# A change to a kernel

A Trainium2 kernel in raw Bass. Each change is traced through the code before it is run; then its result is given, and at the end why.

## The inputs

From the reference program:

~~~python
kernel_name = 'mk_prb_d1_jaxref_r8_7e4c6c'
~~~

The reference program's inputs, by name, type and shape:

~~~text
L0_attn_hidden_states: float32 [4, 1024, 128]
L0_attn_Wq: float32 [1024, 128]
L0_attn_Wk: float32 [1024, 128]
L0_attn_Wv: float32 [1024, 128]
L0_attn_Wa: float32 [16, 128]
L0_attn_ba: float32 [16]
L0_attn_Wb: float32 [16, 128]
L0_attn_bb: float32 [16]
L0_attn_conv_q_w: float32 [1024, 1, 4]
L0_attn_conv_q_b: float32 [1024]
L0_attn_conv_k_w: float32 [1024, 1, 4]
L0_attn_conv_k_b: float32 [1024]
L0_attn_conv_v_w: float32 [1024, 1, 4]
L0_attn_conv_v_b: float32 [1024]
L0_attn_Wg: float32 [1024, 128]
L0_attn_bg: float32 [1024]
L0_attn_Wo: float32 [128, 1024]
L0_ffn_gate_w: float32 [128, 8]
L0_ffn_gate_b: float32 [8]
L0_ffn_w1: float32 [8, 128, 512]
L0_ffn_b1: float32 [8, 512]
L0_ffn_w2: float32 [8, 512, 128]
L0_ffn_b2: float32 [8, 128]
~~~

## The kernel

This version passes the check below. Parts that the changes do not touch are left out, as marked.

~~~python
from contextlib import ExitStack
import concourse.bass as bass
from concourse import mybir
F32 = mybir.dt.float32
ALU = mybir.AluOpType
ACT = mybir.ActivationFunctionType
AX = mybir.AxisListType
B, T, D = 4, 1024, 128
H, DH = 16, 64
C = H * DH
TAPS = 4
E, FF = 8, 512
P = 128
S = B * T
NT = S // P
GT = 512 // P
NG = NT // GT
HP = C // P
KF = FF // P
CAPACITY = int(1.25 * S / E)
LN_EPS = 1e-5
NORM_EPS = 1e-12
CLIP = 5.0
# ... lines 24 to 29 stand in the diff
    def on(self, ins):
        ins.then_inc(self.sem, self.step)
        self.n += self.step
# ... lines 33 to 44 stand in the diff
        gate_w = sb("gate_w", [P, E])
        gate_b = sb("gate_b", [1, E])
        ones = sb("ones", [P, P])
# ... lines 48 to 54 left out
        prob = sb("prob", [P, NT, E])
# ... lines 56 to 58 left out
        chosen = sb("chosen", [P, NT, E])
        count = sb("count", [P, NT, E])
        total = sb("total", [P, NT, E])
        before = sb("before", [P, NT, E])
        x_in, small_in, ab_out = sem("x_in"), sem("small_in"), sem("ab_out")
        consts, var_ready, std_ready = sem("consts"), sem("var_ready"), sem("std_ready")
        xn_ready, xT_ps, xT_ready = sem("xn_ready"), sem("xT_ps"), sem("xT_ready")
        logit_ps, logit_max, prob_ready = sem("logit_ps"), sem("logit_max"), sem("prob_ready")
# ... lines 67 to 72 stand in the diff
        block = c2.enter_context(nc.Block())
        x_tiles = x.rearrange("b (n p) d -> p (b n) d", p=P)
        @block.sync
        def _(sp):
            for g in range(NG):
                sp.dma_start(res[:, g * GT:(g + 1) * GT, :], x_tiles[:, g * GT:(g + 1) * GT, :]).then_inc(x_in, 16)
                sp.wait_ge(x_in, 16 * (g + 1))
            sp.dma_start(gate_w[:], dram["gate_w"]).then_inc(small_in, 16)
            sp.dma_start(gate_b[:], dram["gate_b"].rearrange("(a e) -> a e", a=1)).then_inc(small_in, 16)
            sp.dma_start(w_ab[:, 0:H], dram["WaT"]).then_inc(small_in, 16)
            sp.dma_start(w_ab[:, H:2 * H], dram["WbT"]).then_inc(small_in, 16)
            sp.dma_start(b_ab[0:H, :], dram["ba"].rearrange("(h a) -> h a", a=1)).then_inc(small_in, 16)
# ... lines 85 to 90 stand in the diff
        @block.gpsimd
        def _(pool):
            chain = Tally(pool_chain)
            chain.on(nc.gpsimd.memset(ident[:], 0.0))
            chain.on(nc.gpsimd.memset(upto[:], 1.0))
            nc.gpsimd.memset(ones[:], 1.0).then_inc(consts, 1)
            chain.wait(pool)
            nc.gpsimd.affine_select(out=ident[:], in_=ident[:], compare_op=ALU.not_equal, fill=1.0, base=0,
                                    pattern=[[-1, P]], channel_multiplier=1).then_inc(consts, 1)
# ... lines 100 to 105 stand in the diff
            for n in range(NT):
                if n % GT == 0:
                    dve.wait_ge(x_in, 16 * (n // GT + 1))
                chain.on(nc.vector.bn_stats(stats[:, n, :], res[:, n, :]))
# ... lines 110 to 113 left out
            nc.vector.tensor_scalar(rstd[:], meanvar[:, :, 1], LN_EPS, None, ALU.add).then_inc(var_ready, 1)
# ... lines 115 to 117 left out
            for n in range(NT):
                nc.vector.tensor_scalar(xn[:, n, :], res[:, n, :], meanvar[:, n, 0:1], rstd[:, n:n + 1],
                                        ALU.subtract, ALU.mult).then_inc(xn_ready, 1)
            dve.wait_ge(gate_ps, 1)
            for i in range(2):
                half = slice(i * NT // 2, (i + 1) * NT // 2)
# ... lines 124 to 126 left out
                nc.vector.tensor_tensor(decay_x[:, half, :], raw, softplus[:, half, :], ALU.subtract).then_inc(clamped, 1)
# ... lines 128 to 154 left out
            nc.vector.tensor_scalar(chosen[:], place[:].rearrange("p e n -> p n e"), 1.5, None,
                                    ALU.is_lt).then_inc(chosen_ready, 1)
# ... lines 157 to 166 left out
            chain.on(nc.vector.tensor_copy(total[:], ps[7][:, NT * E:2 * NT * E].rearrange("p (n e) -> p n e", e=E)))
            chain.on(nc.vector.memset(before[:, 0, :], 0.0))
            chain.wait(dve)
            for n in range(1, NT):
                chain.on(nc.vector.tensor_tensor(before[:, n, :], before[:, n - 1, :], total[:, n - 1, :], ALU.add))
# ... lines 172 to 180 stand in the diff
            act.wait_ge(var_ready, 1)
            nc.scalar.activation(rstd[:], rstd[:], ACT.Sqrt).then_inc(std_ready, 1)
            for g in range(NG):
                act.wait_ge(xT_ps, g + 1)
                nc.scalar.activation(xT[:, g * 512:(g + 1) * 512], ps[g % 4][:], ACT.Copy).then_inc(xT_ready, 1)
            act.wait_ge(clamped, 2)
            for i in range(2):
                half = slice(i * NT // 2, (i + 1) * NT // 2)
# ... lines 189 to 193 left out
            nc.scalar.activation(softplus[:], softplus[:], ACT.Ln, bias=1.0).then_inc(softplus_ready, 1)
# ... lines 195 to 197 left out
            nc.scalar.activation(prob[:], prob[:], ACT.Exp).then_inc(prob_ready, 1)
            for g in range(NG):
                act.wait_ge(ab_ps, g + 1)
                nc.scalar.activation(ab[:, g * 512:(g + 1) * 512], ps[4 + g % 2][0:2 * H, :], ACT.Sigmoid,
                                     bias=b_ab[:]).then_inc(ab_ready, 1)
        @block.tensor
        def _(pe):
# ... lines 205 to 213 left out
            for n in range(NT):
                if n % GT == 0:
                    pe.wait_ge(xT_ready, n // GT + 1)
# ... lines 217 to 220 left out
            pe.wait_ge(xT_ready, NG)
# ... lines 222 to 229 left out
            for g in range(NG):
                if g >= 2:
                    pe.wait_ge(ab_ready, g - 1)
                nc.tensor.matmul(ps[4 + g % 2][0:2 * H, :], w_ab[:], xT[:, g * 512:(g + 1) * 512],
                                 start=True, stop=True).then_inc(ab_ps, 1)
            pe.wait_ge(chosen_ready, 1)
# ... lines 236 to 289 stand in the diff
    with ExitStack() as c2:
        def sb(name, shape):
            return c2.enter_context(nc.sbuf_tensor(name, shape, F32))
        sem = lambda name: ctx.enter_context(nc.semaphore(name))
        w = sb("w_qkv", [P, 3, P])
        taps = sb("taps", [P, HP, 3, TAPS])
        bias = sb("conv_bias", [P, HP, 3])
# ... lines 297 to 301 left out
        w_in, taps_in = [sem(f"w_in{a}") for a in range(3)], sem("taps_in")
        proj_ps, pre_ready, conv_ready = sem("proj_ps"), sem("pre_ready"), sem("conv_ready")
        conv_chain, qkv_ready = sem("conv_chain"), sem("qkv_ready")
        stored = [sem(f"stored{i}") for i in range(NBUF)]
        taps_now, bias_ready, first_tap, pads, apart = sem("taps_now"), sem("bias_ready"), sem("first_tap"), sem("pads"), sem("apart")
        block = c2.enter_context(nc.Block())
        names = ("q", "k", "v")
        @block.sync
        def _(sp):
            with nc.allow_non_contiguous_dma("taps and biases are small"):
                for a, name in enumerate(names):
                    sp.dma_start(taps[:, :, a, :], dram["conv_%s_w" % name].rearrange("(h p) o k -> p h (o k)", p=P)).then_inc(taps_in, 16)
                    sp.dma_start(bias[:, :, a], dram["conv_%s_b" % name].rearrange("(h p) -> p h", p=P)).then_inc(taps_in, 16)
            with nc.sync.Fori(0, HP) as hp:
                for i in range(STEPS):
                    a, b = divmod(i, B)
                    sp.wait_ge(qkv_ready, hp * STEPS + i + 1 + 2)
                    sp.dma_start(dram["qkv"][a, bass.ts(hp, P), b * T:(b + 1) * T], act_out[:, i % NBUF, :]).then_inc(stored[i % NBUF], 16)
            for i in range(NBUF):
                sp.wait_ge(stored[i], HP * (STEPS // NBUF) * 16 + 16)
        @block.gpsimd
        def _(pool):
            pool.sem_inc(proj_ps, 2 * STEPS)
            with nc.gpsimd.Fori(0, HP) as hp:
                for a, name in enumerate(names):
                    pool.wait_ge(proj_ps, hp * (2 * STEPS) + 2 * B * (a + 1))
                    pool.sem_inc(apart, 1)
                    pool.dma_start(w[:, a, :], dram["W%sT" % name][:, bass.ts(hp, P)]).then_inc(w_in[a], 16)
        @block.tensor
        def _(pe):
            pe.sem_inc(pre_ready, 4)
            with nc.tensor.Fori(0, HP) as hp:
                for i in range(STEPS):
                    a, b = divmod(i, B)
                    if b == 0:
                        pe.wait_ge(w_in[a], hp * 16 + 16)
                    pe.wait_ge(pre_ready, hp * (2 * STEPS) + 2 * i + 2)
                    for half in range(2):
                        ins = nc.tensor.matmul(ps[4 * (i % 2) + half][:], w[:, a, :],
                                               xT[:, b * T + half * 512:b * T + (half + 1) * 512], start=True, stop=True)
                        ins.then_inc(proj_ps, 1)
        @block.scalar
        def _(act):
# ... lines 345 to 348 left out
            with nc.scalar.Fori(0, HP) as hp:
                for i in range(STEPS + 1):
# ... lines 351 to 361 left out
                    if i:
# ... lines 363 to 365 left out
                        act.wait_ge(stored[o % NBUF], (hp * (STEPS // NBUF) + o // NBUF) * 16 + 16)
                        nc.scalar.activation(act_out[:, o % NBUF, :], conv[:, o % 2, :], ACT.Silu,
                                             bias=bias_now[:, o // B:o // B + 1]).then_inc(qkv_ready, 1)
        @block.vector
        def _(dve):
# ... lines 371 to 373 left out
            with nc.vector.Fori(0, HP) as hp:
                dve.wait_ge(conv_ready, hp * STEPS + 2)
                nc.vector.tensor_copy(tap_now[:], taps[:, bass.ds(hp, 1), :, :].rearrange("p o a k -> p (o a) k")).then_inc(taps_now, 1)
                for i in range(STEPS):
                    a = i // B
                    dve.wait_ge(first_tap, hp * STEPS + i + 1)
                    for j in range(1, TAPS):
                        if i == 0 and j == TAPS - 1:
                            dve.wait_ge(qkv_ready, hp * STEPS + 2)
                            nc.vector.tensor_copy(bias_now[:], bias[:, bass.ds(hp, 1), :].rearrange("p o a -> p (o a)")).then_inc(bias_ready, 1)
                        if j > 1:
                            dve.wait_ge(conv_chain, hp * (STEPS * (TAPS - 2)) + i * (TAPS - 2) + j - 1)
                        nc.vector.scalar_tensor_tensor(out=conv[:, i % 2, :], in0=pre[:, i % 2, j:j + T],
# ... lines 387 to 393 stand in the diff
    W = 32
# ... lines 395 to 402 stand in the diff
               diag_out=2 * 16 * R, diag_in=16, inv_chain=2 * (W - 1) + 1, inv_ready=1, inv_out=32, ring_in0=16 * R * CH // 2,
# ... lines 404 to 411 stand in the diff
        sems = {name: ctx.enter_context(nc.semaphore("c_" + name)) for name in PER}
        sem = lambda name: ctx.enter_context(nc.semaphore(name))
# ... lines 414 to 430 left out
        prod = sb("x_prod", [P, W, W])
        ring = sb("ring", [P, 2, 2, M4, P])
# ... lines 433 to 443 stand in the diff
        st_g = sb("st_g", [P, 2, P])
        r = sb("r", [P, M4, DH])
# ... lines 446 to 449 left out
        ones = sb("ones2", [P, P])
        free = prod[:].rearrange("p a b -> p (a b)")
        scr = xb[:, 1, :, :].rearrange("p s t -> p (s t)")[:, 0:512]
        setup, setup2, setup3, fin, fin_ps = sem("c_setup"), sem("c_setup2"), sem("c_setup3"), sem("c_fin"), sem("c_fin_ps")
        apart = sem("c_apart")
        push_ps, push_rows_ready, push_out, span_in, span_chain = [
            sem(n) for n in ("c_push_ps", "c_push_rows", "c_push_out", "c_span_in", "c_span_chain")]
        log_decay, beta, neg_cumlog = gates
        block = c2.enter_context(nc.Block())
# ... lines 459 to 469 left out
        class At:
            def __init__(self, eng, n):
                self.eng, self.n = eng, n
            def wait(self, name, count):
                self.eng.wait_ge(sems[name], self.n * PER[name] + (PER[name] + count))
                if self.eng is nc.sync:
                    self.apart()
            def apart(self):
                self.eng.sem_inc(apart, 1)
            def inc(self, ins, name, by=1):
                ins.then_inc(sems[name], by)
# ... lines 481 to 483 left out
        def _(sp):
            for name in PER:
                sp.sem_inc(sems[name], PER[name])
            with units(nc.sync) as hp:
                with nc.sync.Fori(0, 2) as bp:
                    e = At(sp, hp * 2 + bp)
                    rows, cols = bass.ts(hp, P), bass.ts(bp, 2 * T)
                    e.wait("qk_ps", 0)
# ... lines 492 to 500 stand in the diff
                        for i in range(R):
                            d = slice(i * W, (i + 1) * W)
# ... lines 503 to 518 left out
            sp.wait_ge(sems["y_out"], (UNITS + 1) * 32)
            sp.wait_ge(push_rows_ready, NG)
# ... lines 521 to 523 left out
            for half in range(2):
                past = BACK if half else 0
                for b in range(B):
                    rows = slice((half * B + b) * H, (half * B + b + 1) * H)
# ... lines 528 to 531 left out
        def _(pe):
            pe.wait_ge(setup, 7)
            pe.wait_ge(setup3, 2)
            mm = nc.tensor.matmul
            def front(e):
# ... lines 537 to 547 left out
                for c in range(CH + 1):
                    if c < CH:
                        e.wait("gam_ready", c - 2)
# ... lines 551 to 554 left out
                    if c >= 1:
                        e.wait("g_ready", c)
                        e.inc(mm(cum_ps[(c - 1) % 3], ident_bf[:], mask_bf[:], start=False, stop=True, skip_group_check=True), "mask_ps")
                        o = c - 1
                        e.wait("m_ready", o - 1)
# ... lines 560 to 590 stand in the diff
                e.wait("m32_ready", c + 1)
                e.wait("ring_in%d" % (c % 2), 16 * R * (c // 2 + 1))
                e.wait("w32_ready", c)
                for m in range(M4):
                    last = mm(ps[0][:, m * P:(m + 1) * P], m32[:, c % 2, m, :], ring[:, c % 2, 1, m, :], start=True, stop=True)
# ... lines 596 to 637 left out
            def chain_s(e, c):
                e.wait("uc_ready", c + 1)
                e.wait("y_ready", c)
# ... lines 641 to 644 left out
            def chain_y(e, c):
                e.wait("s_ready", c + 1)
                e.wait("p_ready", c + 1)
                for b in range(2):
                    mm(ps[6][:, b * P:(b + 1) * P], st[:, c % 2, b, :], qg[:, c, b, :], start=True, stop=False, skip_group_check=True)
                    for h in range(2):
                        m = 2 * b + h
                        last = mm(ps[6][heads[h], b * P:(b + 1) * P], u[:, m, :], pT[:, c % 2, m, :], start=False, stop=True,
                                  skip_group_check=True)
                e.inc(last, "y_ps")
            with units(nc.tensor) as hp:
# ... lines 656 to 662 stand in the diff
                    ahead_d(e, 0)
                    for c in range(CH):
                        chain_z0(e, c)
# ... lines 666 to 676 left out
            for n in range(NT):
                if n == 0:
                    pe.wait_ge(sems["push_ready"], UNITS + 1)
                    pe.wait_ge(sems["s_ready"], (UNITS + 1) * CH)
                    pe.wait_ge(sems["y_ready"], (UNITS + 1) * CH)
# ... lines 682 to 687 left out
        def _(act):
            fn = nc.scalar.activation
            act.wait_ge(setup, 7)
            with units(nc.scalar) as hp:
                with nc.scalar.Fori(0, 2) as bp:
# ... lines 693 to 705 left out
                    for c in range(CH + 1):
# ... lines 707 to 717 left out
                        e.wait("mask_ps", c)
                        for m in range(M4):
# ... lines 720 to 736 stand in the diff
                        for i in (0, 64):
                            last = fn(m32[i:i + 32, c % 2, :, i + 32:i + 64], neg_m[i:i + 32, of(c), i + 32:i + 64], ACT.Copy)
# ... lines 739 to 776 left out
        def _(pool):
# ... lines 778 to 813 left out
        def _(dve):
# ... lines 815 to 819 left out
            with units(nc.vector) as hp:
                with nc.vector.Fori(0, 2) as bp:
# ... lines 822 to 824 left out
                    def link(ins):
                        n[0] += 1
                        e.inc(ins, "vec_chain")
                        e.wait("vec_chain", n[0])
                    e.wait("m_ready", 0)
                    e.wait("gam_ready", 0)
                    for dst, src in ((la, log_decay), (bt, beta), (ng, neg_cumlog)):
# ... lines 832 to 842 stand in the diff
                        e.wait("kv_tok", c + 1)
                        e.inc(d.tensor_reduce(kmax[:, of(c)], tok[:, c, 0, :, :].rearrange("p b (h j) -> p (b h) j", h=2), AX.X, ALU.max,
# ... lines 845 to 854 left out
                    for c in range(CH):
                        e.wait("kk_ps", c + 1)
                        e.wait("gam_ready", c + 1)
# ... lines 858 to 868 left out
                    for s in range(W - 2, -1, -1):
                        w = W - 1 - s
                        e.inc(d.tensor_tensor(prod[:, 0:w, 0:w], xb[:, 1, s + 1:W, s + 1:W],
                                              diag[:, s:s + 1, s + 1:W].broadcast_to([P, w, w]), ALU.mult), "inv_chain")
                        i += 1
                        e.wait("inv_chain", i)
                        e.inc(d.tensor_reduce(xb[:, 1, s + 1:W, s], prod[:, 0:w, 0:w], AX.X, ALU.add), "inv_chain")
# ... lines 876 to 889 stand in the diff
                        e.inc(d.tensor_tensor(by_bh(pT[:, c % 2, :, :]), qk_pair, by_bh(gam[:, of(c), :]), ALU.mult), "p_ready")
                    def inverse(c):
                        e.wait("x32_ps", c + 1)
                        e.wait("z_ps", c - 1)
# ... lines 894 to 900 left out
                    e.wait("inv_chain", i + 1)
# ... lines 902 to 904 left out
                    for c in range(CH):
                        e.wait("z0_ps", c + 1)
                        e.wait("z_ps", c)
# ... lines 908 to 937 left out
                    e.inc(d.tensor_tensor(view, by_cbh(umax), by_cbh(kmax), ALU.mult), "push_ready")
# ... lines 939 to 949 left out
            push_now, keep = span[:, 0, :], span[:, 1, :]
            keep_next = xb[:, 0, :, :].rearrange("p s t -> p (s t)")[:, 0:W2]
            back = 1
            while back < BACK:
# ... lines 954 to 959 left out
                keep, keep_next = keep_next, keep
# ... lines 961 to 973 left out
def replay(nc, ctx, dram, tag=""):
    HALF = DH // 2
    TB = 32
    NB = T // TB
    G = B * H
    with ExitStack() as c2:
        def sb(name, shape):
            return c2.enter_context(nc.sbuf_tensor(name + tag, shape, F32))
        sem = lambda name: ctx.enter_context(nc.semaphore(name + tag))
# ... lines 983 to 996 left out
        y_out = [sem(f"y_out{i}") for i in range(2)]
        y_ready, chain_s, state_ready, qprod_ready = sem("y_ready"), sem("step_chain"), sem("state_ready"), sem("qprod_ready")
        LOADS = 2 * B * 3
        block = c2.enter_context(nc.Block())
        rows = lambda half, b: slice(half * G + b * H, half * G + (b + 1) * H)
        @block.sync
        def _(sp):
# ... lines 1004 to 1020 left out
        def _(pe):
            pe.nop()
        @block.gpsimd
        def _(pool):
            with nc.gpsimd.Fori(0, NB // 2) as it:
                for t in range(2 * TB):
                    par, tt = divmod(t, TB)
                    pool.wait_ge(state_ready, it * (2 * TB) + t + 1)
                    nc.gpsimd.tensor_tensor(qprod[:, t % 2, :, :], state[:],
                                            qk[:, par, 0, :, tt:tt + 1].rearrange("p j o -> p o j").broadcast_to([P, HALF, DH]),
                                            ALU.mult).then_inc(qprod_ready, 1)
        @block.scalar
        def _(act):
            with nc.scalar.Fori(0, NB // 2) as it:
                for par in range(2):
                    act.wait_ge(norm_sq, it * 2 + par + 1)
                    nc.scalar.activation(norm[:], norm[:], ACT.Sqrt).then_inc(norm_root, 1)
                    act.wait_ge(y_ready, it * 2 + par + 1 + 2)
                    for half in range(2):
                        for b in range(B):
                            tok = bass.ds(it * (2 * TB) + (b * T + par * TB), TB)
                            act.dma_start(dram["yT"][:, tok].rearrange("(h g i) t -> g h i t", h=H, g=2)[half],
                                          y[rows(half, b), par, :, :]).then_inc(y_out[par], 16)
            for par in range(2):
                act.wait_ge(y_out[par], NB // 2 * 2 * B * 16 + 16)
# ... lines 1046 to 1099 left out
def gate_and_output(nc, ctx, ps, xT, res, dram, out):
    with ExitStack() as c2:
        def sb(name, shape):
            return c2.enter_context(nc.sbuf_tensor(name, shape, F32))
        sem = lambda name: ctx.enter_context(nc.semaphore(name))
# ... lines 1105 to 1109 left out
        w_in, g_ps, g_ready = sem("wgo_in"), sem("g_ps"), sem("g_ready")
        y_in = [sem(f"y_in{i}") for i in range(2)]
        gated, o_ps, o_ready, o_out = sem("gated"), sem("o_ps"), sem("o_ready"), sem("o_out")
        block = c2.enter_context(nc.Block())
        out_tiles = out.rearrange("b (n p) d -> p (b n) d", p=P)
        @block.sync
        def _(sp):
            sp.dma_start(wg[:], dram["WgT"]).then_inc(w_in, 16)
            sp.dma_start(wo[:], dram["WoT"].rearrange("(h p) d -> p h d", p=P)).then_inc(w_in, 16)
            with nc.allow_non_contiguous_dma("bg is small"):
                sp.dma_start(bg[:], dram["bg"].rearrange("(h p) -> p h", p=P)).then_inc(w_in, 16)
            for g in range(NG):
                if g >= 2:
                    sp.wait_ge(gated, (g - 1) * HP)
                sp.dma_start(yt[:, g % 2, :, :], dram["yT"][:, g * 512:(g + 1) * 512].rearrange("(h p) t -> p h t", p=P)).then_inc(y_in[g % 2], 16)
        @block.gpsimd
        def _(pool):
            for g in range(NG):
                pool.wait_ge(o_ready, g + 1)
                pool.dma_start(out_tiles[:, g * GT:(g + 1) * GT, :], res[:, g * GT:(g + 1) * GT, :]).then_inc(o_out, 16)
            pool.wait_ge(o_out, 16 * NG)
        @block.tensor
        def _(pe):
            pe.wait_ge(w_in, 48)
            for g in range(NG + 1):
                if g < NG:
                    for hp in range(HP):
                        u = g * HP + hp
                        if u >= 4:
                            pe.wait_ge(g_ready, u - 3)
                        nc.tensor.matmul(ps[u % 4][:], wg[:, hp * P:(hp + 1) * P], xT[:, g * 512:(g + 1) * 512],
                                         start=True, stop=True).then_inc(g_ps, 1)
                if g >= 1:
                    o = g - 1
                    pe.wait_ge(gated, (o + 1) * HP)
                    if o >= 2:
                        pe.wait_ge(o_ready, o - 1)
                    for j in range(GT):
                        for hp in range(HP):
                            last = nc.tensor.matmul(ps[4 + o % 2][:, j * P:(j + 1) * P], gate[:, o % 2, hp, j * P:(j + 1) * P],
                                                    wo[:, hp, :], start=(hp == 0), stop=(hp == HP - 1))
                    last.then_inc(o_ps, 1)
        @block.scalar
        def _(act):
            act.wait_ge(w_in, 48)
            for g in range(NG):
                if g >= 2:
                    act.wait_ge(o_ps, g - 1)
                for hp in range(HP):
                    u = g * HP + hp
                    act.wait_ge(g_ps, u + 1)
                    nc.scalar.activation(gate[:, g % 2, hp, :], ps[u % 4][:], ACT.Silu, bias=bg[:, hp:hp + 1]).then_inc(g_ready, 1)
        @block.vector
        def _(dve):
            for g in range(NG):
                dve.wait_ge(y_in[g % 2], (g // 2 + 1) * 16)
                for hp in range(HP):
                    dve.wait_ge(g_ready, g * HP + hp + 1)
                    nc.vector.tensor_tensor(gate[:, g % 2, hp, :], gate[:, g % 2, hp, :], yt[:, g % 2, hp, :],
                                            ALU.mult).then_inc(gated, 1)
                dve.wait_ge(o_ps, g + 1)
                rows = res[:, g * GT:(g + 1) * GT, :]
                nc.vector.tensor_tensor(rows, rows, ps[4 + g % 2][:].rearrange("p (j d) -> p j d", d=D),
                                        ALU.add).then_inc(o_ready, 1)
def build(nc, x, dram, out):
    dram["push"] = nc.dram_tensor("push_scratch", (H, S), F32, kind="Internal").ap()
    with ExitStack() as ctx:
        PS = ctx.enter_context(nc.psum_tensor("PS", [P, 8, 512], F32))
# ... lines 1178 to 1192 stand in the diff
                replay(nc, ctx, dram)
        gate_and_output(nc, ctx, ps, xT, res, dram, out)
# ... lines 1195 to 1207 left out
    arrays, dram = {}, {}
# ... lines 1209 to 1211 left out
        dram[name] = nc.dram_tensor("in_" + name, a.shape, mybir.dt.from_np(a.dtype), kind="ExternalInput").ap()
# ... lines 1213 to 1221 left out
~~~

## The check

Each version is built for the chip and then run in the instruction-level simulator with its race detector on. The run must end, and the outputs must be finite and agree with the reference within bounds. A version can fail by a data race, a semaphore race, a deadlock, NaN or inf, wrong values, a read of memory that it has not written, or a refusal by the build. The simulator fills memory that was never written with NaN and refuses most reads of bytes that still belong to an earlier tile.

## Change 1, to the kernel above

~~~diff
--- before.py
+++ after.py
@@ -24,6 +24,8 @@
 SAFE = 4.9
 BACK = 32
 FALLBACK = True
+ROWS = E * CAPACITY
+FAR = 1 << 20
 class Tally:
     def __init__(self, sem, base=0, step=1):
         self.sem, self.base, self.step, self.n = sem, base, step, 0
@@ -33,12 +35,17 @@
         return self.n
     def wait(self, eng, n=None):
         eng.wait_ge(self.sem, self.base + (self.n if n is None else n))
-def norm_and_route(nc, ctx, ps, x, xT, res, wte, ident, gates, dram):
+def norm_and_route(nc, ctx, ps, x, xT, res, route, ident, gates, dram):
     def sb(name, shape):
         return c2.enter_context(nc.sbuf_tensor(name, shape, F32))
     with ExitStack() as c2:
         sem = lambda name: ctx.enter_context(nc.semaphore(name))
-        xn = sb("xn", [P, NT, D])
+        xn = route["xn"]
+        wte = sb("wte", [P, NT, E])
+        eoff = sb("eoff", [P, E])
+        zero = sb("zero", [P, CAPACITY])
+        slot = sb("slot", [P, 2, NT])
+        away = sb("away", [P, 2, NT])
         stats = sb("stats", [P, NT, 6])
         meanvar = sb("meanvar", [P, NT, 2])
         rstd = sb("rstd", [P, NT])
@@ -67,6 +74,7 @@
         ab_ps, ab_ready = sem("ab_ps"), sem("ab_ready")
         chosen_ready, count_ps, dve_chain = sem("chosen_ready"), sem("count_ps"), sem("dve_chain")
         pool_chain = sem("pool_chain")
+        zeroed, buf_clear = sem("zeroed"), sem("buf_clear")
         gate_ps, clamped, exp_ready, softplus_ready, logs_ready, cumlog_ps = [
             sem(n) for n in ("gate_ps", "clamped", "exp_ready", "softplus_ready", "logs_ready", "cumlog_ps")]
         log_decay, beta, neg_cumlog = gates
@@ -85,6 +93,11 @@
             sp.dma_start(b_ab[H:2 * H, :], dram["bb"].rearrange("(h a) -> h a", a=1)).then_inc(small_in, 16)
             sp.dma_start(b_ab_row[:, 0:H], dram["ba"].rearrange("(a h) -> a h", a=1)).then_inc(small_in, 16)
             sp.dma_start(b_ab_row[:, H:2 * H], dram["bb"].rearrange("(a h) -> a h", a=1)).then_inc(small_in, 16)
+            sp.wait_ge(zeroed, 1)
+            for e in range(E):
+                sp.dma_start(dram["moe_in"][e * CAPACITY:(e + 1) * CAPACITY, :].rearrange("(p r) d -> p (r d)", p=P),
+                             zero[:]).then_inc(buf_clear, 16)
+            sp.wait_ge(buf_clear, 16 * E)
             sp.wait_ge(ab_ready, NG)
             sp.dma_start(dram["ab"], ab[:]).then_inc(ab_out, 16)
             sp.wait_ge(ab_out, 16)
@@ -100,6 +113,9 @@
             nc.gpsimd.affine_select(out=upto[:], in_=upto[:], compare_op=ALU.is_ge, fill=0.0, base=0,
                                     pattern=[[1, P]], channel_multiplier=-1).then_inc(consts, 1)
             nc.gpsimd.memset(beats[:], 0.0).then_inc(consts, 1)
+            nc.gpsimd.memset(zero[:], 0.0).then_inc(zeroed, 1)
+            for e in range(E):
+                nc.gpsimd.memset(eoff[:, e:e + 1], float(e * CAPACITY)).then_inc(zeroed, 1)
         @block.vector
         def _(dve):
             chain = Tally(dve_chain)
@@ -172,9 +188,35 @@
                 chain.wait(dve)
             chain.on(nc.vector.tensor_tensor(count[:], count[:], before[:], ALU.add))
             chain.wait(dve)
-            chain.on(nc.vector.tensor_scalar(count[:], count[:], float(CAPACITY) + 0.5, None, ALU.is_lt))
-            chain.wait(dve)
-            chain.on(nc.vector.tensor_tensor(wte[:], prob[:], count[:], ALU.mult))
+            keep, spot, mine = total, before, chosen
+            by_e = lambda t: t.unsqueeze(2).broadcast_to([P, NT, E])
+            chain.on(nc.vector.tensor_scalar(keep[:], count[:], float(CAPACITY) + 0.5, None, ALU.is_lt))
+            chain.wait(dve)
+            dve.wait_ge(zeroed, 1 + E)
+            chain.on(nc.vector.tensor_tensor(keep[:], keep[:], chosen[:], ALU.mult))
+            chain.on(nc.vector.tensor_tensor(count[:], count[:], eoff[:].unsqueeze(1).broadcast_to([P, NT, E]), ALU.add))
+            chain.wait(dve)
+            chain.on(nc.vector.tensor_tensor(wte[:], prob[:], keep[:], ALU.mult))
+            chain.on(nc.vector.tensor_tensor(spot[:], count[:], keep[:], ALU.mult))
+            chain.wait(dve)
+            chain.on(nc.vector.tensor_reduce(slot[:, 0, :], spot[:], AX.X, ALU.max))
+            chain.on(nc.vector.tensor_reduce(slot[:, 1, :], spot[:], AX.X, ALU.add))
+            chain.wait(dve)
+            chain.on(nc.vector.tensor_tensor(slot[:, 1, :], slot[:, 1, :], slot[:, 0, :], ALU.subtract))
+            for i, same in enumerate((ALU.is_equal, ALU.is_lt)):
+                chain.on(nc.vector.tensor_tensor(mine[:], spot[:], by_e(slot[:, 0, :]), same))
+                chain.wait(dve)
+                chain.on(nc.vector.tensor_tensor(mine[:], mine[:], wte[:], ALU.mult))
+                chain.wait(dve)
+                chain.on(nc.vector.tensor_reduce(route["share"][:, i, :], mine[:], AX.X, ALU.add))
+                chain.wait(dve)
+            chain.on(nc.vector.tensor_scalar(away[:], slot[:], 0.5, float(FAR), ALU.is_lt, ALU.mult))
+            chain.on(nc.vector.tensor_scalar(slot[:], slot[:], -1.0, None, ALU.add))
+            chain.wait(dve)
+            chain.on(nc.vector.tensor_tensor(away[:], away[:], slot[:], ALU.add))
+            chain.on(nc.vector.tensor_scalar(route["fetch"][:], slot[:], 0.0, None, ALU.max))
+            chain.wait(dve)
+            chain.on(nc.vector.tensor_copy(route["put"][:], away[:]))
             chain.wait(dve)
         @block.scalar
         def _(act):
@@ -236,54 +278,138 @@
             flat = chosen[:].rearrange("p n e -> p (n e)")
             nc.tensor.matmul(ps[7][:, 0:NT * E], upto[:], flat, start=True, stop=True)
             nc.tensor.matmul(ps[7][:, NT * E:2 * NT * E], ones[:], flat, start=True, stop=True).then_inc(count_ps, 1)
-def expert_biases(nc, ctx, ps, res, wte, b1, ident, dram):
+def experts(nc, ctx, PS, ps, res, route, ident, dram):
+    CT = CAPACITY // P
+    HALF = CAPACITY // 2
     with ExitStack() as c2:
         def sb(name, shape):
             return c2.enter_context(nc.sbuf_tensor(name, shape, F32))
         sem = lambda name: ctx.enter_context(nc.semaphore(name))
-        b1_rows = sb("b1_rows", [E * KF, P])
-        b2 = sb("b2", [E, D])
-        wteT = sb("wteT", [E, S])
-        b_in, setup_ps, setup_ready = sem("b_in"), sem("setup_ps"), sem("setup_ready")
-        bias_ps, bias_added = sem("bias_ps"), sem("bias_added")
+        xn = route["xn"]
+        w1, w2 = sb("w1", [P, E, FF]), sb("w2", [P, E, KF, D])
+        b1_rows, b1 = sb("b1_rows", [E * KF, P]), sb("b1", [P, E * KF])
+        b2 = sb("b2", [1, E * D])
+        ones = sb("one_row", [1, P])
+        rows_in = sb("rows_in", [P, 2, CT, D])
+        xeT = sb("xeT", [P, 2, CAPACITY])
+        hidden = sb("hidden", [P, 2, KF, CAPACITY])
+        rows_out = sb("rows_out", [P, 2, CT, D])
+        back = sb("back", [P, 2, NT, D])
+        w_in, put_done, one_ready = sem("moe_w_in"), sem("put_done"), sem("one_ready")
+        xe_in = [sem("xe_in%d" % i) for i in range(2)]
+        b1_ps, b1_ready = sem("b1_ps"), sem("b1_ready")
+        xe_ps, xe_ready, h_ps, h_ready, o_ps, o_ready = [
+            sem(n) for n in ("xe_ps", "xe_ready", "h_ps", "h_ready", "oe_ps", "oe_ready")]
+        stored = [sem("oe_stored%d" % i) for i in range(2)]
+        fetched, first_added = [sem("fetched%d" % i) for i in range(2)], sem("first_added")
         block = c2.enter_context(nc.Block())
+        rows_of = lambda t, e: t[e * CAPACITY:(e + 1) * CAPACITY, :].rearrange("(j p) d -> p j d", p=P)
         @block.sync
         def _(sp):
-            sp.dma_start(b1_rows[:], dram["b1"].rearrange("e (k f) -> (e k) f", f=P)).then_inc(b_in, 16)
-            sp.dma_start(b2[:], dram["b2"]).then_inc(b_in, 16)
+            sp.dma_start(b1_rows[:], dram["b1"].rearrange("e (k f) -> (e k) f", f=P)).then_inc(w_in, 16)
+            sp.dma_start(b2[:], dram["b2"].rearrange("(a e) d -> a (e d)", a=1)).then_inc(w_in, 16)
+            sp.dma_start(w1[:], dram["w1"].rearrange("e d f -> d e f")).then_inc(w_in, 16)
+            sp.dma_start(w2[:], dram["w2"].rearrange("e (k f) d -> f e k d", f=P)).then_inc(w_in, 16)
+            sp.wait_ge(put_done, 2 * NT * 16)
+            for e in range(E):
+                if e >= 2:
+                    sp.wait_ge(xe_ps, e - 1)
+                sp.dma_start(rows_in[:, e % 2, :, :], rows_of(dram["moe_in"], e)).then_inc(xe_in[e % 2], 16)
+                if e >= 1:
+                    sp.wait_ge(o_ready, e)
+                    sp.dma_start(rows_of(dram["moe_out"], e - 1), rows_out[:, (e - 1) % 2, :, :]).then_inc(stored[(e - 1) % 2], 16)
+            sp.wait_ge(o_ready, E)
+            sp.dma_start(rows_of(dram["moe_out"], E - 1), rows_out[:, (E - 1) % 2, :, :]).then_inc(stored[(E - 1) % 2], 16)
+        @block.gpsimd
+        def _(pool):
+            nc.gpsimd.memset(ones[:], 1.0).then_inc(one_ready, 1)
+            for n in range(NT):
+                for i in range(2):
+                    pool.indirect_dma_start(dram["moe_in"], bass.IndirectOffsetOnAxis(ap=route["put"][:, i, n:n + 1], axis=0),
+                                            xn[:, n, :], None, bounds_check=ROWS - 1, oob_is_err=False).then_inc(put_done, 16)
+            for i in range(2):
+                pool.wait_ge(stored[i], 16 * E // 2)
+            for n in range(NT):
+                for i in range(2):
+                    pool.indirect_dma_start(back[:, i, n, :], None, dram["moe_out"],
+                                            bass.IndirectOffsetOnAxis(ap=route["fetch"][:, i, n:n + 1], axis=0)).then_inc(fetched[n % 2], 16)
         @block.tensor
         def _(pe):
-            pe.wait_ge(b_in, 32)
-            nc.tensor.transpose(ps[0][:, 0:E * KF], b1_rows[:], ident[0:E * KF, 0:E * KF]).then_inc(setup_ps, 1)
-            for g in range(NG):
-                if g >= 2:
-                    pe.wait_ge(setup_ready, g)
-                for j in range(GT):
-                    last = nc.tensor.transpose(ps[1 + g % 2][0:E, j * P:(j + 1) * P], wte[:, g * GT + j, :], ident[:])
-                last.then_inc(setup_ps, 1)
-            for g in range(NG):
-                pe.wait_ge(setup_ready, g + 2)
-                if g >= 2:
-                    pe.wait_ge(bias_added, g - 1)
-                for j in range(GT):
-                    n = g * GT + j
-                    last = nc.tensor.matmul(ps[6 + g % 2][:, j * P:(j + 1) * P], wteT[:, n * P:(n + 1) * P], b2[:],
-                                            start=True, stop=True)
-                last.then_inc(bias_ps, 1)
+            mm = nc.tensor.matmul
+            def turn(e):
+                pe.wait_ge(xe_in[e % 2], 16 * (e // 2 + 1))
+                if e >= 1:
+                    pe.wait_ge(xe_ready, e)
+                for j in range(CT):
+                    last = nc.tensor.transpose(ps[j // 3][:, j % 3 * P:(j % 3 + 1) * P], rows_in[:, e % 2, j, :], ident[:])
+                last.then_inc(xe_ps, 1)
+            pe.wait_ge(w_in, 64)
+            nc.tensor.transpose(ps[6][:, 0:E * KF], b1_rows[:], ident[0:E * KF, 0:E * KF]).then_inc(b1_ps, 1)
+            pe.wait_ge(one_ready, 1)
+            turn(0)
+            for e in range(E):
+                pe.wait_ge(xe_ready, e + 1)
+                for k in range(KF):
+                    u = e * KF + k
+                    if u >= 2:
+                        pe.wait_ge(h_ready, u - 1)
+                    for half in range(2):
+                        last = mm(ps[2 + 2 * (k % 2) + half][:, 0:HALF], w1[:, e, k * P:(k + 1) * P],
+                                  xeT[:, e % 2, half * HALF:(half + 1) * HALF], start=True, stop=True)
+                    last.then_inc(h_ps, 1)
+                if e + 1 < E:
+                    turn(e + 1)
+                pe.wait_ge(h_ready, (e + 1) * KF)
+                if e == 0:
+                    pe.wait_ge(b1_ready, 1)
+                else:
+                    pe.wait_ge(o_ready, e)
+                for j in range(CT):
+                    out = ps[6 + j // 3][:, j % 3 * P:(j % 3 + 1) * P]
+                    for k in range(KF):
+                        mm(out, hidden[:, e % 2, k, j * P:(j + 1) * P], w2[:, e, k, :], start=(k == 0), stop=False)
+                    last = mm(out, ones[:], b2[:, e * D:(e + 1) * D], start=False, stop=True)
+                last.then_inc(o_ps, 1)
         @block.scalar
         def _(act):
-            act.wait_ge(setup_ps, 1)
-            nc.scalar.activation(b1[:], ps[0][:, 0:E * KF], ACT.Copy).then_inc(setup_ready, 1)
-            for g in range(NG):
-                act.wait_ge(setup_ps, g + 2)
-                nc.scalar.activation(wteT[:, g * 512:(g + 1) * 512], ps[1 + g % 2][0:E, :], ACT.Copy).then_inc(setup_ready, 1)
+            act.wait_ge(b1_ps, 1)
+            nc.scalar.activation(b1[:], ps[6][:, 0:E * KF], ACT.Copy).then_inc(b1_ready, 1)
+            act.wait_ge(b1_ready, 1)
+            def take(e):
+                act.wait_ge(xe_ps, e + 1)
+                if e >= 2:
+                    act.wait_ge(h_ps, (e - 1) * KF)
+                nc.scalar.activation(xeT[:, e % 2, 0:3 * P], ps[0][:, 0:3 * P], ACT.Copy)
+                nc.scalar.activation(xeT[:, e % 2, 3 * P:CAPACITY], ps[1][:, 0:CAPACITY - 3 * P], ACT.Copy).then_inc(xe_ready, 1)
+            take(0)
+            for e in range(E):
+                for k in range(KF):
+                    u = e * KF + k
+                    act.wait_ge(h_ps, u + 1)
+                    if k == 0 and e >= 2:
+                        act.wait_ge(o_ps, e - 1)
+                    nc.scalar.activation(hidden[:, e % 2, k, :].rearrange("p (a t) -> p a t", a=2),
+                                         PS[:, 2 + 2 * (k % 2):4 + 2 * (k % 2), 0:HALF], ACT.Relu, bias=b1[:, u:u + 1]).then_inc(h_ready, 1)
+                if e + 1 < E:
+                    take(e + 1)
         @block.vector
         def _(dve):
-            for g in range(NG):
-                dve.wait_ge(bias_ps, g + 1)
-                rows = res[:, g * GT:(g + 1) * GT, :]
-                nc.vector.tensor_tensor(rows, rows, ps[6 + g % 2][:].rearrange("p (j d) -> p j d", d=D),
-                                        ALU.add).then_inc(bias_added, 1)
+            for e in range(E):
+                dve.wait_ge(o_ps, e + 1)
+                if e >= 2:
+                    dve.wait_ge(stored[e % 2], 16 * (e // 2))
+                flat = rows_out[:, e % 2, :, :].rearrange("p j d -> p (j d)")
+                nc.vector.tensor_copy(flat[:, 0:3 * P], ps[6][:, 0:3 * P])
+                nc.vector.tensor_copy(flat[:, 3 * P:CAPACITY], ps[7][:, 0:CAPACITY - 3 * P]).then_inc(o_ready, 1)
+            for n in range(NT):
+                dve.wait_ge(fetched[n % 2], 32 * (n // 2 + 1))
+                for i in range(2):
+                    if i == 1:
+                        dve.wait_ge(first_added, n + 1)
+                    ins = nc.vector.scalar_tensor_tensor(out=res[:, n, :], in0=back[:, i, n, :], scalar=route["share"][:, i, n:n + 1],
+                                                         in1=res[:, n, :], op0=ALU.mult, op1=ALU.add)
+                    if i == 0:
+                        ins.then_inc(first_added, 1)
 def project(nc, ctx, ps, xT, dram):
     STEPS = 3 * B
     NBUF = 3
@@ -387,7 +513,7 @@
                                                        scalar=tap_now[:, a, j:j + 1], in1=conv[:, i % 2, :],
                                                        op0=ALU.mult, op1=ALU.add)\
                             .then_inc(conv_ready if j == TAPS - 1 else conv_chain, 1)
-def chunked(nc, ctx, PS, ps, xT, res, wte, b1, ident, gates, unsafe, dram):
+def chunked(nc, ctx, PS, ps, ident, gates, unsafe, dram):
     CH = T // P
     M4 = 4
     CM = CH * M4
@@ -395,8 +521,6 @@
     R = P // W
     BF16 = mybir.dt.bfloat16
     UNITS = HP * B // 2
-    assert HP == E
-    GU = NG // 2
     LOG_LIMIT = 1500.0
     PER = dict(qkv_in=48, kv_ps=CH, kv_tok=CH, k_sq=CH, ss_ready=CH, km_ready=CH, root_ready=1, vec_chain=6, vec_ready=1, mv_ready=CH,
                cum_ps=CH, g_ready=CH, mask_ps=CH, gam_ready=CH, kk_ps=CH, m_ready=CH, kgqg_ready=CH,
@@ -404,8 +528,7 @@
                ring_in1=16 * R * CH // 2, m32_ready=CH, qk_ps=CH, p_ready=CH, w32_ps=CH,
                w32_ready=CH, x32_ps=CH, x2_ready=CH, t32_ps=CH, t2_ready=CH, w64_ps=CH, w64_ready=CH, x64_ps=CH, x64_ready=CH,
                z0_ps=CH, r_ready=CH, z_ps=CH, u_ready=CH, uc_ready=CH, um_ready=CH, s_ps=CH, sg_ready=CH, s_ready=CH,
-               y_ps=CH, y_ready=CH, y_out=16 * 2, push_ready=1,
-               w_in=32, moe_vecs=1, h_ps=GU * KF, h_ready=GU * KF, out_ps=GU, out_added=GU)
+               y_ps=CH, y_ready=CH, y_out=16 * 2, push_ready=1)
     with ExitStack() as c2:
         def sb(name, shape, dt=F32):
             return c2.enter_context(nc.sbuf_tensor(name, shape, dt))
@@ -433,11 +556,8 @@
         m32 = sb("m32", [P, 2, M4, P])
         w32 = sb("w32", [P, M4, P])
         late = sb("late", [P, 8, M4 * P])
-        hidden = late[:].rearrange("p (a k) t -> p a k t", a=2)
         push_rows = late[0:H].rearrange("h a t -> h (a t)")
         pT, x2 = [late[:, 2 * i:2 * i + 2, :].rearrange("p a (m t) -> p a m t", m=M4) for i in range(2)]
-        w1, w2 = sb("w1", [P, FF]), sb("w2", [P, KF, D])
-        b1_now, wte_now = sb("b1_now", [P, KF]), sb("wte_now", [P, GU * GT])
         t2 = sb("t2", [64, M4, 64])
         w64 = sb("w64", [P, M4, 64])
         st = sb("st", [P, 2, 2, P])
@@ -492,9 +612,6 @@
                     e.wait("kgqg_ready", 0)
                     for i, t in enumerate((q, k, v)):
                         e.inc(sp.dma_start(t[:].rearrange("p b t -> p (b t)"), dram["qkv"][i, rows, cols]), "qkv_in", 16)
-                    e.wait("out_ps", 0)
-                    e.inc(sp.dma_start(w1[:], dram["w1"][bass.ds(hp, 1), :, :].rearrange("o d f -> d (o f)")), "w_in", 16)
-                    e.inc(sp.dma_start(w2[:], dram["w2"][bass.ds(hp, 1), :, :].rearrange("o (k f) d -> f (o k) d", f=P)), "w_in", 16)
                     for c0, c1 in ((0, CH - 2), (CH - 2, CH)):
                         e.wait("m_ready", c1)
                         ms = slice(c0 * M4, c1 * M4)
@@ -560,31 +677,11 @@
                         for b, h, m in each:
                             last = mm(kk_ps[o % 2][h][:, b * P:(b + 1) * P], kc[heads[h], o, b, :], kc[heads[h], o, b, :], start=True, stop=True)
                         e.inc(last, "kk_ps")
-            def moe(e, bp):
-                e.wait("m_ready", CH)
-                e.wait("gam_ready", CH)
-                e.wait("w_in", 32)
-                e.wait("inv_chain", 36)
-                for g in range(GU + 1):
-                    if g < GU:
-                        for k in range(KF):
-                            u = g * KF + k
-                            if u >= 4:
-                                e.wait("h_ready", u - 3)
-                            e.inc(mm(ps[u % 4], w1[:, k * P:(k + 1) * P], xT[:, bass.ds(bp * (GU * 512) + g * 512, 512)],
-                                     start=True, stop=True), "h_ps")
-                    if g >= 1:
-                        o = g - 1
-                        e.wait("h_ready", (o + 1) * KF)
-                        for j in range(GT):
-                            for k in range(KF):
-                                last = mm(ps[4 + o][:, j * P:(j + 1) * P], hidden[:, o % 2, k, j * P:(j + 1) * P], w2[:, k, :],
-                                          start=(k == 0), stop=(k == KF - 1))
-                        e.inc(last, "out_ps")
             def ahead_a(e, c):
                 e.wait("p_ready", c)
                 if c == 0:
-                    e.wait("out_added", GU)
+                    e.wait("m_ready", CH)
+                    e.wait("gam_ready", CH)
                 for b, h, m in each:
                     last = mm(ps[3 + h][:, b * P:(b + 1) * P], kc[heads[h], c, b, :], qc[heads[h], c, b, :], start=True, stop=True)
                 e.inc(last, "qk_ps")
@@ -656,7 +753,6 @@
                 with nc.tensor.Fori(0, 2) as bp:
                     e = At(pe, hp * 2 + bp)
                     front(e)
-                    moe(e, bp)
                     ahead_a(e, 0)
                     ahead_b(e, 0)
                     ahead_c(e, 0)
@@ -720,17 +816,6 @@
                             cm = (c - 1) * M4 + m
                             last = fn(gam[:, cm, :], cum_ps[(c - 1) % 3][:, m * P:(m + 1) * P], ACT.Exp, bias=ng[:, cm:cm + 1])
                         e.inc(last, "gam_ready")
-                    e.wait("moe_vecs", 1)
-                    for u in range(GU * KF):
-                        g, k = divmod(u, KF)
-                        if g >= 2:
-                            e.wait("out_ps", g - 1)
-                        e.wait("h_ps", u + 1)
-                        if u == 0:
-                            e.wait("z_ps", 0)
-                            e.wait("y_ps", 0)
-                        e.inc(fn(hidden[:, g % 2, k, :], ps[u % 4], ACT.Relu, bias=b1_now[:, k:k + 1]), "h_ready")
-                    e.wait("out_ps", GU)
                     def blocks32(c):
                         e.wait("m_ready", c + 1)
                         e.wait("w32_ps", c - 1)
@@ -832,11 +917,6 @@
                         view = src[:].rearrange("p (b c) h -> p c b h", b=B)[:, :, bass.ds(bp * 2, 2), bass.ds(hp * 2, 2)]
                         last = d.tensor_copy(dst[:].rearrange("p (c b h) -> p c b h", c=CH, b=2), view)
                     link(last)
-                    e.wait("h_ready", 0)
-                    e.wait("out_added", 0)
-                    d.tensor_copy(b1_now[:], b1[:, bass.ds(hp * KF, KF)])
-                    e.inc(d.tensor_copy(wte_now[:], wte[:, bass.ds(bp * (GU * GT), GU * GT), bass.ds(hp, 1)].rearrange("p n o -> p (n o)")),
-                          "moe_vecs")
                     for c in range(CH):
                         e.wait("k_sq", c + 1)
                         e.inc(d.tensor_reduce(ss[:, of(c)], sq[:, c % 2, :, :].rearrange("p b (h j) -> p (b h) j", h=2), AX.X, ALU.add), "ss_ready")
@@ -876,14 +956,6 @@
                         i += 1
                         e.wait("inv_chain", i)
                     e.inc(d.tensor_copy(xb[:, 0, :, :], xb[:, 1, :, :].rearrange("p t s -> p s t")), "inv_ready")
-                    for g in range(GU):
-                        e.wait("out_ps", g + 1)
-                        for j in range(GT):
-                            n = g * GT + j
-                            row = res[:, bass.ds(bp * (GU * GT) + n, 1), :].rearrange("p o d -> p (o d)")
-                            last = d.scalar_tensor_tensor(out=row, in0=ps[4 + g][:, j * P:(j + 1) * P], scalar=wte_now[:, n:n + 1],
-                                                          in1=row, op0=ALU.mult, op1=ALU.add)
-                        e.inc(last, "out_added")
                     def decays(c):
                         e.wait("qk_ps", c + 1)
                         e.wait("y_ps", c - 1)
@@ -1178,15 +1250,21 @@
         ps = [PS[:, i, :] for i in range(8)]
         xT = ctx.enter_context(nc.sbuf_tensor("xT", [P, S], F32))
         res = ctx.enter_context(nc.sbuf_tensor("res", [P, NT, D], F32))
-        wte = ctx.enter_context(nc.sbuf_tensor("wte", [P, NT, E], F32))
         ident = ctx.enter_context(nc.sbuf_tensor("ident", [P, P], F32))
         gates = [ctx.enter_context(nc.sbuf_tensor(name, [P, NT, H], F32)) for name in ("log_decay", "beta", "neg_cumlog")]
         unsafe = ctx.enter_context(nc.sbuf_tensor("unsafe", [P, 1], mybir.dt.int32))
-        norm_and_route(nc, ctx, ps, x, xT, res, wte, ident, gates, dram)
-        b1 = ctx.enter_context(nc.sbuf_tensor("b1", [P, E * KF], F32))
-        expert_biases(nc, ctx, ps, res, wte, b1, ident, dram)
+        dram["moe_in"] = nc.dram_tensor("moe_in", (ROWS, D), F32, kind="Internal").ap()
+        dram["moe_out"] = nc.dram_tensor("moe_out", (ROWS, D), F32, kind="Internal").ap()
+        with ExitStack() as c2:
+            I32 = mybir.dt.int32
+            route = {"xn": c2.enter_context(nc.sbuf_tensor("xn", [P, NT, D], F32)),
+                     "share": c2.enter_context(nc.sbuf_tensor("share", [P, 2, NT], F32)),
+                     "put": c2.enter_context(nc.sbuf_tensor("put", [P, 2, NT], I32)),
+                     "fetch": c2.enter_context(nc.sbuf_tensor("fetch", [P, 2, NT], I32))}
+            norm_and_route(nc, ctx, ps, x, xT, res, route, ident, gates, dram)
+            experts(nc, ctx, PS, ps, res, route, ident, dram)
         project(nc, ctx, ps, xT, dram)
-        chunked(nc, ctx, PS, ps, xT, res, wte, b1, ident, gates, unsafe, dram)
+        chunked(nc, ctx, PS, ps, ident, gates, unsafe, dram)
         if FALLBACK:
             flag = nc.values_load(unsafe[0:1, 0:1], min_val=0, max_val=1)
             with nc.If(flag != 0):
~~~

### Trace

1. The hunks, in order.
 - Constants: `ROWS = E * CAPACITY` = 8·640 = 5120, `FAR` = 1048576.
 - `norm_and_route`: `xn` now comes from `route`; new `wte`, `eoff`, `zero`, `slot`, `away`; semaphores `zeroed`, `buf_clear`; sync clears `moe_in`; Pool writes `zero` and `eoff`; VectorE computes `share`, `fetch`, `put`.
 - `expert_biases` becomes `experts`: scatter into `moe_in`, eight dense experts on PSUM banks 0-7, store to `moe_out`, gather into `back`, add to `res`.
 - `chunked`: the `moe` phase, its buffers, six `PER` entries and their waits go.
 - `build`: two DRAM tensors and a scoped `route`.

2. Clearing. `zero` is [128, 640]. A 640×128 slice as `"(p r) d -> p (r d)"` has r = 5, so 5·128 = 640 columns, and the shapes match. Pool increments `zeroed` first for `zero`, then eight times for `eoff`; sync waits for 1 and VectorE for 1 + E = 9. Eight DMAs raise `buf_clear`, and the only wait is for the full 128. The scatter sits in the next block, after that wait.

3. Routing. Positions are tested against 640.5, so they count from 1. `spot` is position + 640e where kept, otherwise 0; `slot[:, 0]` is the maximum and `slot[:, 1]` the sum minus it. With nothing kept, `slot` is 0, `away` becomes 1048576 − 1, above `bounds_check=ROWS - 1` = 5119, while `fetch` is max(−1, 0) = 0. Does row 0 then leak into the result? `share` multiplies by `wte[:] = prob * keep`, and keep is 0 there, so the weight is 0. For two kept experts, `is_equal` selects the larger slot and `is_lt` the other. Both integers are below 2^24, exact in fp32.

4. Reuse of names in that chain: `keep, spot, mine = total, before, chosen`. `before` is last read by the count addition, followed by `chain.wait(dve)`. `chosen` is read by the PE into bank 7 (`count_ps`), whose copies to VectorE feed `total`; the multiplication by `chosen` is waited on before `mine` is written. Each share reduction is waited on before `mine` is rewritten. `away` reads `slot` just ahead of the in-place `slot - 1`; that is a read followed by a later write on one engine, with no wait between them. The following wait covers both results.

5. Space in `experts`, in KiB per partition: xT 16, res 16, gates 6, xn 16, w1 16, w2 16, b2 4, rows_in 5, xeT 5, hidden 20, rows_out 5, back 32, and small tensors about 3. The sum is near 160, far under 208.

6. PSUM in `experts`. `turn` fills bank 0 columns 0-383 and bank 1 columns 0-255; `take` reads those ranges. `turn(e)` waits `xe_ready` ≥ e, so the previous read is over. Hidden products use banks 2,3 for even k and 4,5 for odd k, 320 columns each; unit u waits `h_ready` ≥ u − 1, which covers unit u − 2. Output groups take 128 columns of banks 6 and 7 and run one after another, so a later `start` clears only finished groups' bits. Bank 6 is guarded by `b1_ready` at e = 0 and by `o_ready` ≥ e later. The bias matmul has K = 1 and M = 128, with `ones` behind `one_ready`.

7. Can the expert pipeline stall? Sync issues loads 0 and 1, then waits `o_ready` 1. The PE does turn(0), hidden 0, turn(1), output 0, and needs only those loads. Load 2 waits `xe_ps` 1 and precedes the wait for `o_ready` 2; turn(2) therefore has its data. At e = 7 load 7 waits `xe_ps` 6, met by turn(5). `hidden[e % 2]` waits `o_ps` ≥ e − 1 and `xeT[e % 2]` waits `h_ps` ≥ 4(e − 1). The cycle never closes.

8. DMA semaphores of loads and stores. `xe_in[e % 2]` has one load in flight: load 2 is issued after turn(0), which waited for 16. `stored[e % 2]`: VectorE waits 16 before refilling buffer 0 at e = 2, so store 2 follows store 0's completion. Pool's final wait is 16·8//2 = 64 on each, the full total. `put_done` carries 64 scatters, and its only wait is 2·32·16 = 1024, again the total. `w_in` is waited at 64, also total.

9. The gathers: `bass.IndirectOffsetOnAxis(ap=route["fetch"][:, i, n:n + 1], axis=0)).then_inc(fetched[n % 2], 16)` in a double loop with no wait inside. Is each partial wait tied to its own DMAs? For n = 0, two gathers add 32 to `fetched[0]`; n = 2 adds another 32, n = 4 another, to a total of 512. VectorE waits `dve.wait_ge(fetched[n % 2], 32 * (n // 2 + 1))`: 32 for n = 0, 272 for n = 16, 512 for n = 30.
 Pool does not wait for VectorE before issuing n = 2. With n = 0, i = 1 still short of some engines, increments from n = 2 can bring the count to 32. The Trainium skill's DMA page says exactly this: engines finish independently, and a wait for a multiple of 16 can pass on a later DMA's increments when two in flight share one semaphore. Splitting by parity only separates n from n + 1, not n from n + 2. Only the last waits, at 512, are safe.

10. What the early pass would expose: `scalar_tensor_tensor` reads `back[:, i, n, :]` while its gather may be landing, so a data race is a consequence of the same count. The printed loads elsewhere avoid this: `x_in` is waited after each DMA, and `y_in[g % 2]` is throttled by `gated`. The additions to `res` themselves are ordered by `first_added` ≥ n + 1.

11. Scatter rows: kept slots are distinct, so the 64 unordered scatters write disjoint rows; dropped ones exceed 5119. How a checker bounds an indirect write is not shown.

12. `chunked` removals. PE loses `w_in`, `inv_chain` 36, `h_ready`, `out_added`; `ahead_a` at c = 0 takes over `m_ready` CH and `gam_ready` CH before banks 3 and 4 are overwritten. ACT loses `z_ps` 0, `y_ps` 0 and the `out_ps` waits; the first two guarded `hidden`, which shared `late`. `decays` still waits `qk_ps` and `y_ps` before `pT`. Some lines are left out, and no failure follows from the printed ones.

13. Weighing: routing, space, banks and pipeline close. The `fetched` waits do not, because sixteen pairs of gathers per semaphore are in flight with partial waits. That holds on the structure of the code rather than on a value. The forecast is a semaphore race, with the read of `back` as its data-race companion.

Verdict before the run: it fails with a semaphore race (chance of passing: 14 in 100).

### Result

The version failed with a semaphore race.

~~~text
SemaphoreRace: DVE (I-1581) waits for semaphore $141 fetched0 >= 32, which can be met by Pool (I-875) (incremented it to 16), Pool (I-878) (incremented it to 32) and also by Pool (I-911) (incremented it to 112), Pool (I-914) (incremented it to 128): on hardware the wait may pass after either.
~~~

## Trying a fix

Step 9 found this fault. `fetched0 >= 32` is VectorE's wait at n = 0; Pool's I-875 and I-878 (counts 16 and 32) are its two gathers, while I-911 and I-914 (112 and 128) are the pair of n = 6, issued with no intervening wait.

~~~diff
--- before.py
+++ after.py
@@ -331,4 +331,6 @@
                 pool.wait_ge(stored[i], 16 * E // 2)
             for n in range(NT):
+                if n >= 2:
+                    pool.wait_ge(fetched[n % 2], 32 * (n // 2))
                 for i in range(2):
                     pool.indirect_dma_start(back[:, i, n, :], None, dram["moe_out"],
~~~

Before pair n, Pool now waits for the full 32 * (n // 2) of the earlier pairs on that semaphore. Later increments therefore follow those that each VectorE wait counts. Pool depends only on gathers already issued, so no cycle arises, and no semaphore or space is added. The remaining risk is a fault that the first message hid, chiefly how the checker orders the 64 scatters into `moe_in`, whose rows it may not tell apart. Chance of passing: 77 in 100.

The patched version passed the check.

The pass confirms that Pool's wait makes the partial waits on `fetched` sound, and that the checker accepts the 64 scatters about which the forecast was wary; the patched version was not run on a chip. The patch cures the fault. It gives up issuing all 64 gathers ahead: at most four, those of two tiles, are now in flight. The printed code shows no other place to mend.

## Why change 1 failed

The deciding rule is on the Trainium skill's DMA page: up to 16 engines finish independently, and a threshold on a semaphore shared by DMAs in flight can be filled by a later DMA. Among DMAs, an increment that a wait does not count is harmless only when ordered after the wait or after the counted increments. The old code needed no such order here, since it had no gathers. On a chip, `scalar_tensor_tensor` could read `back` before its rows land.

The trace in hindsight. The forecast was right, and step 9 decided it. One number there is false: "272 for n = 16"; the code gives 32 · (16 // 2 + 1) = 288. The finding does not depend on it.

Step 10's data race on `back` is a consequence of the same early pass; the message does not name it. The patched version removes it by ordering each later pair of gathers after the ones that the wait counts. Steps 4 and 12 rest partly on left-out lines. The pass leaves steps 3, 5, 6, 7, 8 and 11 without objection from the checker.

To carry over. When a change issues many DMAs without throttling, total what each completion semaphore collects, and accept a wait only if every increment that it does not count is ordered after the wait or after the increments that it counts; a wait for the full total leaves none uncounted. Alternating two semaphores by parity does not help when the issuer can run several turns ahead with no wait for the earlier DMAs on that semaphore or for their reader.
